# A change to a kernel

A Trainium2 kernel in Tile for eight cores. Each change is traced through the code before it is run; then its result is given, and at the end why.

## The inputs

From the reference program:

~~~python
kernel_name = 'mk_cond_seq_d1_seqx_r2_8a3083'
~~~

The reference program's inputs, by name, type and shape, before any split over the cores:

~~~text
x: bfloat16 [2, 2048, 512]
cond_1024: bfloat16 [2, 512]
L0_cond_g1: bfloat16 [512]
L0_cond_g2: bfloat16 [512]
L0_cond_w_qkv: bfloat16 [512, 1536]
L0_cond_b_qkv: bfloat16 [1536]
L0_cond_w_ao: bfloat16 [512, 512]
L0_cond_b_ao: bfloat16 [512]
L0_cond_w_fc: bfloat16 [512, 4096]
L0_cond_b_fc: bfloat16 [4096]
L0_cond_w_fo: bfloat16 [2048, 512]
L0_cond_b_fo: bfloat16 [512]
L0_cond_w_t1: bfloat16 [512, 1024]
L0_cond_b_t1: bfloat16 [1024]
L0_cond_w_t2: bfloat16 [512, 2048]
L0_cond_b_t2: bfloat16 [2048]
~~~

## The kernel

This version passes the check below.

~~~python
import numpy as np
import concourse.bass as bass
from concourse import mybir
from contextlib import ExitStack
F32 = mybir.dt.float32
F32R = mybir.dt.float32r
BF = mybir.dt.bfloat16
AF = mybir.ActivationFunctionType
ALU = mybir.AluOpType
AX = mybir.AxisListType
P = 128
T = 2048
D = 512
HD = 32
EPS = float(np.finfo(np.float32).eps)
SCALE = 1.0 / float(np.sqrt(HD))
PRE = "L0_cond_"
def input_shard_spec():
    return {"x": ("core_a", None, None), "cond_1024": ("core_a", None)}
def _rope_tables():
    inv = 1.0 / 10000.0 ** (np.arange(0, HD, 2, dtype=np.float32) / np.float32(HD))
    ang = inv[:, None].astype(np.float32) * np.arange(T, dtype=np.float32)[None, :]
    cos = np.repeat(np.cos(ang), 2, axis=0)
    sin = np.repeat(np.sin(ang), 2, axis=0)
    sin[0::2] *= -1.0
    tab = np.stack([np.tile(cos, (4, 1)), np.tile(sin, (4, 1))], axis=1)
    return np.ascontiguousarray(tab, np.float32)
def kernel(tc, ins, outs):
    with ExitStack() as es:
        _body(tc, ins, outs, es)
def _body(tc, ins, outs, es):
    nc = tc.nc
    w = {k[len(PRE):]: v for k, v in ins.items() if k.startswith(PRE)}
    x, cond, out = ins["x"], ins["cond_1024"], outs[0]
    tab_d = nc.inline_tensor(_rope_tables(), name="rope_tab")
    eye = np.eye(P, dtype=np.float32)
    cst_d = nc.inline_tensor(np.ascontiguousarray(np.stack([eye, eye[np.arange(P) ^ 1]], axis=1)), name="cst_tab")
    zk = np.zeros((33, T), np.float32)
    zk[0] = 1.0
    z_d = nc.inline_tensor(zk, name="z_tab")
    GROUPS = [list(range(8))]
    ET = mybir.EngineType
    s1p = es.enter_context(tc.tile_pool(name="s1p", bufs=3, space=bass.MemoryType.PSUM))
    fp = es.enter_context(tc.tile_pool(name="fp", bufs=1, space=bass.MemoryType.PSUM))
    s2p = es.enter_context(tc.tile_pool(name="s2p", bufs=3, space=bass.MemoryType.PSUM))
    accp = es.enter_context(tc.tile_pool(name="accp", bufs=1, space=bass.MemoryType.PSUM))
    keep = es.enter_context(tc.tile_pool(name="keep", bufs=1))
    def FB(shape=(P, 512), dt=F32, name="ft"):
        return fp.tile(list(shape), dt, tag="F", name=name)
    def S1B(shape=(P, 512), dt=F32, name="s1"):
        return s1p.tile(list(shape), dt, tag="S1", name=name)
    def S2B(shape=(P, 512), dt=F32, name="s2"):
        return s2p.tile(list(shape), dt, tag="S2", name=name)
    rot = [0]
    def R3(shape=(P, 512), dt=F32, name="r3"):
        rot[0] += 1
        return FB(shape, dt, name) if rot[0] % 4 == 0 else S1B(shape, dt, name)
    def R6(shape=(P, 512), dt=F32, name="r6"):
        rot[0] += 1
        return S2B(shape, dt, name) if rot[0] % 2 == 0 else S1B(shape, dt, name)
    ident = keep.tile([P, P], BF, name="ident")
    kA = [keep.tile([P, T], F32R, name=f"kA{i}") for i in range(2)]
    qA = keep.tile([P, 8, 512], F32R, name="qA")
    perm = keep.tile([P, P], F32R, name="perm")
    V = keep.tile([P, 16, 4, 33], BF, name="V")
    wfc = keep.tile([P, 4, 4096], BF, name="wfc")
    wao = keep.tile([P, 4, D], BF, name="wao")
    xown = keep.tile([P, 4, D], BF, name="xown")
    bao = keep.tile([P, D], BF, name="bao")
    vrow = keep.tile([P, P], BF, name="vrow")
    vecs = keep.tile([P, 72], F32, name="vecs")
    ab = keep.tile([P, 16], F32, name="ab")
    bfo = keep.tile([P, D], BF, name="bfo")
    bfc4 = keep.tile([P, P], BF, name="bfc4")
    id4 = keep.tile([P, 32], BF, name="id4")
    mh = keep.tile([P, 4], F32, name="mh")
    atp = es.enter_context(tc.tile_pool(name="atp", bufs=2))
    wk4 = es.enter_context(tc.tile_pool(name="wk4", bufs=4))
    wk5 = es.enter_context(tc.tile_pool(name="wk5", bufs=5))
    pro_es = ExitStack()
    pro = pro_es.enter_context(tc.tile_pool(name="pro", bufs=1))
    pro2 = pro_es.enter_context(tc.tile_pool(name="pro2", bufs=2))
    man = tc.manual_schedule(engines={ET.PE, ET.Activation, ET.DVE, ET.Pool})
    man.__enter__()
    cst = pro.tile([P, 2, P], F32, name="cst")
    xnat = pro.tile([P, 16, D], BF, tag="xn", name="xnat")
    wt1 = pro.tile([P, 4, 1024], BF, tag="wt1", name="wt1")
    wt2 = [pro.tile([P, 4, 1024], BF, tag="wt2", name="wt2a"), None]
    wraw = pro.tile([P, 4, 3, P], BF, name="wraw")
    brow = pro.tile([P, P], BF, name="brow")
    tab = pro.tile([P, 2, T], F32, name="tab")
    def row(ap):
        return ap.rearrange("(a p) -> a p", p=P)
    def xblk(b):
        nc.sync.dma_start(out=xnat[:, 4 * b:4 * b + 4, :], in_=x[0, b * 512:(b + 1) * 512, :].rearrange("(t p) d -> p t d", p=P))
    nc.vector.memset(vrow[:], 0.0)
    nc.vector.memset(brow[:], 0.0)
    xblk(0)
    nc.scalar.dma_start(out=vrow[0:4, :], in_=row(cond[0, :]))
    nc.gpsimd.dma_start(out=cst[:], in_=cst_d[:, :, :])
    xblk(1)
    nc.scalar.dma_start(out=vrow[4:12, :], in_=row(w["b_t1"][:]))
    xblk(2)
    nc.scalar.dma_start(out=vrow[12:28, :], in_=row(w["b_t2"][:]))
    nc.gpsimd.dma_start(out=vrow[28:32, :], in_=row(w["g1"][:]))
    nc.gpsimd.dma_start(out=vrow[32:36, :], in_=row(w["g2"][:]))
    nc.gpsimd.dma_start(out=vrow[36:68, :], in_=row(w["b_fc"][:]))
    pid = nc.sync.partition_id()
    hg = pid % 4
    nc.sync.dma_start(out=wt1[:], in_=w["w_t1"][:, :].rearrange("(a p) f -> p a f", p=P))
    xblk(3)
    nc.sync.dma_start(out=wt2[0][:], in_=w["w_t2"][:, 0:1024].rearrange("(a p) f -> p a f", p=P))
    nc.sync.dma_start(out=brow[0:3, :], in_=w["b_qkv"][:].rearrange("(c x) -> c x", c=3)[:, bass.ds(hg * 128, 128)])
    for c in range(3):
        nc.sync.dma_start(out=wraw[:, :, c, :],
                          in_=w["w_qkv"][:, bass.ds(hg * 128 + c * 512, 128)].rearrange("(a p) f -> p a f", p=P))
    for b in range(4):
        nc.sync.dma_start(out=tab[:, :, b * 512:(b + 1) * 512], in_=tab_d[:, :, b * 512:(b + 1) * 512])
    nc.sync.dma_start(out=xown[:], in_=x[0, :, :].rearrange("(c j p) d -> p c j d", j=4, p=P)[:, :, bass.ds(hg, 1), :].rearrange("p c o d -> p c (o d)"))
    nc.sync.dma_start(out=wao[:], in_=w["w_ao"][:, :].rearrange("(a p) f -> p a f", p=P))
    nc.sync.dma_start(out=bao[:], in_=w["b_ao"][:].rearrange("(o f) -> o f", o=1).partition_broadcast(P))
    nc.sync.dma_start(out=bfo[:], in_=w["b_fo"][:].rearrange("(o f) -> o f", o=1).partition_broadcast(P))
    for r0 in (32, 96):
        nc.sync.dma_start(out=qA[r0:r0 + 32, :, :].bitcast(F32), in_=z_d[1:33, 0:512].unsqueeze(1).to_broadcast([32, 8, 512]))
        for i in range(2):
            nc.sync.dma_start(out=kA[i][r0:r0 + 32, :].bitcast(F32), in_=z_d[0:32, :])
    nc.gpsimd.memset(mh[:], -0.5)
    nc.gpsimd.memset(V[:, :, :, 32:33], 1.0)
    mxs = []
    for i in range(2):
        t = keep.tile([P, 4, P], BF, name=f"mx{i}")
        nc.gpsimd.memset(t[:], 0.0)
        mxs.append(t)
    nc.vector.tensor_copy(out=ident[:], in_=cst[:, 0, :])
    nc.vector.tensor_copy(out=perm[:], in_=cst[:, 1, :])
    for i in range(4):
        for k in range(2):
            nc.vector.tensor_copy(out=id4[32 * i:32 * i + 32, 16 * k:16 * k + 16],
                                  in_=cst[32 * i:32 * i + 32, 0, 32 * i + 16 - 16 * k:32 * i + 32 - 16 * k])
    xT = pro.tile([P, 4, T], F32R, name="xT")
    ssq = pro.tile([P, 16], F32, name="ssq")
    rr = pro.tile([P, 16], F32, name="rr")
    rhi = pro.tile([P, 16], BF, name="rhi")
    rlo = pro.tile([P, 16], F32, name="rlo")
    sqj = pro.tile([P, D], BF, name="sqj")
    sqv = pro.tile([P, D], BF, name="sqv")
    def xn_stats(b):
        na = 4 * b + (2, 3, 3, 2)[b]
        for t in range(4 * b, na):
            nc.scalar.activation(sqj[:], xnat[:, t, :], AF.Square, scale=1.0 / float(np.sqrt(D)), accum_out=ssq[:, t:t + 1])
        for t in range(na, 4 * b + 4):
            nc.vector.tensor_tensor_reduce(out=sqv[:], in0=xnat[:, t, :], in1=xnat[:, t, :], scale=1.0 / D, scalar=0.0,
                                           op0=ALU.mult, op1=ALU.add, accum_out=ssq[:, t:t + 1])
        s = slice(4 * b, 4 * b + 4)
        nc.gpsimd.tensor_scalar_add(out=rr[:, s], in0=ssq[:, s], scalar1=EPS)
        nc.gpsimd.tensor_tensor(out=rr[:, s], in0=rr[:, s], in1=mh[:], op=ALU.pow)
    def xn_diag(b):
        s = slice(4 * b, 4 * b + 4)
        dg = pro2.tile([P, 4, 2, P], BF, tag=("ta", "ta", "tb", "tb")[b], name="dg")
        for t in range(4):
            nc.vector.tensor_scalar_mul(out=dg[:, t, 0, :], in0=ident[:], scalar1=rr[:, 4 * b + t:4 * b + t + 1])
        nc.vector.tensor_copy(out=rhi[:, s], in_=rr[:, s])
        nc.vector.tensor_tensor(out=rlo[:, s], in0=rr[:, s], in1=rhi[:, s], op=ALU.subtract)
        for t in range(4):
            nc.vector.tensor_scalar_mul(out=dg[:, t, 1, :], in0=ident[:], scalar1=rlo[:, 4 * b + t:4 * b + t + 1])
        return dg
    def xn_mm(b, dg, split):
        for a in range(4):
            pt = R6()
            for t in range(4):
                for i in range(2):
                    nc.tensor.matmul(pt[:, t * P:(t + 1) * P], lhsT=xnat[:, 4 * b + t, a * P:(a + 1) * P], rhs=dg[:, t, i, :],
                                     start=(t == 0 and i == 0), stop=(i == 1), skip_group_check=True)
            dst = xT[:, a, b * 512:(b + 1) * 512]
            if a != 1:
                nc.scalar.activation(dst, pt[:], AF.Copy)
            else:
                nc.vector.tensor_copy(out=dst, in_=pt[:])
    xn_stats(0)
    xn_stats(1)
    xn_stats(2)
    dg0 = xn_diag(0)
    dg1 = xn_diag(1)
    xn_mm(0, dg0, 0)
    xn_stats(3)
    vt = FB((P, P), BF, "vt")
    nc.tensor.transpose(vt[:], vrow[:], ident[:])
    nc.vector.tensor_copy(out=vecs[:], in_=vt[:, 0:72])
    condT = pro.tile([P, 4], BF, name="condT")
    nc.vector.tensor_copy(out=condT[:], in_=vecs[:, 0:4])
    dg2 = xn_diag(2)
    xn_mm(1, dg1, 1)
    t1 = FB((P, 8), F32, "t1")
    for o in range(8):
        for a in range(4):
            nc.tensor.matmul(t1[:, o:o + 1], lhsT=wt1[:, a, o * P:(o + 1) * P], rhs=condT[:, a:a + 1],
                             start=(o == 0 and a == 0), stop=(a == 3), skip_group_check=True)
    u = pro.tile([P, 8], F32, name="u")
    nc.vector.tensor_tensor(out=u[:], in0=t1[:], in1=vecs[:, 4:12], op=ALU.add)
    eg = pro.tile([P, 4], F32, name="eg")
    nc.scalar.activation(eg[:], u[:, 4:8], AF.Exp, scale=-1.0)
    nc.vector.tensor_scalar_add(out=eg[:], in0=eg[:], scalar1=1.0)
    sg = pro.tile([P, 4], F32, name="sg")
    nc.vector.reciprocal(out=sg[:], in_=eg[:])
    hid = pro.tile([P, 4], F32, name="hid")
    nc.vector.tensor_tensor(out=hid[:], in0=u[:, 0:4], in1=u[:, 4:8], op=ALU.mult)
    nc.vector.tensor_tensor(out=hid[:], in0=hid[:], in1=sg[:], op=ALU.mult)
    hl = pro.tile([P, 4, 2], BF, name="hl")
    nc.vector.tensor_copy(out=hl[:, :, 0], in_=hid[:])
    nc.vector.tensor_tensor(out=hl[:, :, 1], in0=hid[:], in1=hl[:, :, 0], op=ALU.subtract)
    xn_mm(2, dg2, 1)
    dg3 = xn_diag(3)
    tp = pro.tile([P, 16], F32, name="tp")
    def t2_mm(half, t2, os_):
        for o in os_:
            for a in range(4):
                nc.tensor.matmul(t2[:, o, :], lhsT=wt2[half][:, a, o * P:(o + 1) * P], rhs=hl[:, a, :],
                                 start=(o == 0 and a == 0), stop=(a == 3), skip_group_check=True)
    def t2_fin(half, t2):
        t2s = pro.tile([P, 8, 2], F32, name=f"t2s{half}")
        nc.vector.tensor_copy(out=t2s[:], in_=t2[:])
        hsl = slice(8 * half, 8 * half + 8)
        nc.vector.tensor_tensor(out=tp[:, hsl], in0=t2s[:, :, 0], in1=t2s[:, :, 1], op=ALU.add)
        nc.vector.tensor_tensor(out=tp[:, hsl], in0=tp[:, hsl], in1=vecs[:, 12 + 8 * half:20 + 8 * half], op=ALU.add)
        b0 = 8 * half
        nc.vector.scalar_tensor_tensor(out=ab[:, b0:b0 + 4], in0=tp[:, b0 + 4:b0 + 8], scalar=1.0,
                                       in1=vecs[:, 28 + 4 * half:32 + 4 * half], op0=ALU.add, op1=ALU.mult)
        nc.vector.tensor_copy(out=ab[:, b0 + 4:b0 + 8], in_=tp[:, b0:b0 + 4])
    t2 = FB((P, 8, 2), F32, "t2")
    t2_mm(0, t2, range(8))
    t2_fin(0, t2)
    wt2[1] = pro.tile([P, 4, 1024], BF, tag="wt2", name="wt2b")
    nc.sync.dma_start(out=wt2[1][:], in_=w["w_t2"][:, 1024:2048].rearrange("(a p) f -> p a f", p=P))
    wsc = pro.tile([P, 4, 3, P], F32R, name="wsc")
    for a in range(4):
        if a % 2 == 0:
            nc.scalar.activation(wsc[:, a, :, :], wraw[:, a, :, :], AF.Copy, scale=ab[:, a:a + 1])
        else:
            nc.vector.tensor_scalar_mul(out=wsc[:, a, :, :], in0=wraw[:, a, :, :], scalar1=ab[:, a:a + 1])
    sh2 = pro.tile([P, 4, 2], BF, name="sh2")
    nc.vector.tensor_copy(out=sh2[:, :, 0], in_=ab[:, 4:8])
    nc.vector.tensor_tensor(out=sh2[:, :, 1], in0=ab[:, 4:8], in1=sh2[:, :, 0], op=ALU.subtract)
    xn_mm(3, dg3, 1)
    bt = FB((P, P), BF, "bt")
    nc.tensor.transpose(bt[:], brow[:], ident[:])
    cqk = pro.tile([P, 3], F32, name="cqk")
    nc.vector.tensor_copy(out=cqk[:], in_=bt[:, 0:3])
    cps = FB((P, 3, 2), F32, "cps")
    for c in range(3):
        for a in range(4):
            nc.tensor.matmul(cps[:, c, :], lhsT=wraw[:, a, c, :], rhs=sh2[:, a, :], start=(c == 0 and a == 0), stop=(a == 3),
                             skip_group_check=True)
    nc.vector.tensor_tensor(out=cqk[:], in0=cps[:, :, 0], in1=cqk[:], op=ALU.add)
    nc.vector.tensor_tensor(out=cqk[:], in0=cps[:, :, 1], in1=cqk[:], op=ALU.add)
    qkT = pro.tile([P, 2, T], F32R, tag="xn", name="qkT")
    qT, kT = qkT[:, 0, :], qkT[:, 1, :]
    kqt = []
    def raw_half(ci, b, p, half):
        for a in (2 * half, 2 * half + 1):
            nc.tensor.matmul(p[:], lhsT=wsc[:, a, ci, :], rhs=xT[:, a, b * 512:(b + 1) * 512], start=(a == 0), stop=(a == 3))
    def raw(ci, b, p=None):
        if p is None:
            p = R3(name="raw")
            raw_half(ci, b, p, 0)
        raw_half(ci, b, p, 1)
        if ci == 0 and b:
            if not kqt:
                kqt.append(pro.tile([P, 3, 512], F32R, tag="wt1", name="kqt"))
            ks = kqt[0][:, b - 1, :]
        else:
            ks = pro2.tile([P, 512], F32R, name="ks")
        nc.scalar.activation(ks[:], p[:], AF.Identity, bias=cqk[:, ci:ci + 1])
        return ks
    def rope(ci, b, ks, fast, late=False):
        p = FB(name="rotp") if late else R3(name="rotp")
        nc.tensor.matmul(p[:], lhsT=perm[:], rhs=ks[:], start=True, stop=True)
        bs = slice(b * 512, (b + 1) * 512)
        dst = (qT, kT)[ci][:, bs]
        ta = pro2.tile([P, 512], F32, tag="ta", name="ta")
        tb = pro2.tile([P, 512], F32, tag="tb", name="tb")
        eng = nc.vector if fast else nc.gpsimd
        (nc.gpsimd if ci else eng).tensor_tensor(out=ta[:], in0=ks[:].bitcast(F32), in1=tab[:, 0, bs], op=ALU.mult)
        nc.vector.tensor_tensor(out=tb[:], in0=p[:], in1=tab[:, 1, bs], op=ALU.mult)
        eng.tensor_tensor(out=dst, in0=ta[:], in1=tb[:], op=ALU.add)
        for h in range(4):
            r0 = 64 * (h % 2)
            d2 = kA[h // 2][r0:r0 + 32, bs] if ci else qA[r0:r0 + 32, 2 * b + h // 2, :]
            nc.sync.dma_start(out=d2.bitcast(F32), in_=(qT, kT)[ci][32 * h:32 * h + 32, bs].bitcast(F32))
    def vraw(b):
        p = R3(name="raw")
        for a in range(4):
            nc.tensor.matmul(p[:], lhsT=wsc[:, a, 2, :], rhs=xT[:, a, b * 512:(b + 1) * 512], start=(a == 0), stop=(a == 3))
        vs = pro2.tile([P, 512], BF, name="vs")
        nc.scalar.activation(vs[:], p[:], AF.Identity, bias=cqk[:, 2:3])
        return vs
    def vtr(b, vs, R=None):
        p = (R or R3)((P, 4, P), BF, name="vtp")
        for t in range(4):
            nc.tensor.transpose(p[:, t, :], vs[:, t * P:(t + 1) * P], ident[:])
        nc.scalar.activation(V[:, 4 * b:4 * b + 4, :, 0:32], p[:].rearrange("p t (h d) -> p t h d", h=4), AF.Copy)
    units = [(c, hp) for c in range(4) for hp in range(2)]
    NU = len(units)
    NS = 16 * NU
    pms = {}
    def s1_mm(n, hi, ap, big=0):
        u, r = divmod(n, 16)
        c, hp = units[u]
        j, kc = divmod(r, 4)
        h = 2 * hp + hi
        col = c * 512 + j * P
        if big:
            r0 = 64 * hi
            r1 = r0 + big
            nc.tensor.matmul(ap, lhsT=qA[r0:r1, u, j * P:(j + 1) * P], rhs=kA[hp][r0:r1, kc * 512:(kc + 1) * 512],
                             start=True, stop=True, tile_position=(r0, 0))
            return
        nc.tensor.matmul(ap, lhsT=qT[32 * h:32 * h + 32, col:col + P],
                         rhs=kT[32 * h:32 * h + 32, kc * 512:(kc + 1) * 512], start=True, stop=True, tile_position=(32 * h, 0))
    def s1_red(n, hi, t):
        u, r = divmod(n, 16)
        j, kc = divmod(r, 4)
        if u not in pms:
            pms[u] = wk4.tile([P, 4, 4, 2], F32, name="pm")
        pm = pms[u]
        if hi is None:
            nc.vector.tensor_reduce(out=pm[:, j, kc, :], in_=t[:], axis=AX.X, op=ALU.max)
        else:
            nc.vector.tensor_reduce(out=pm[:, j, kc, hi:hi + 1], in_=t[:], axis=AX.X, op=ALU.max)
    def mx_make(u):
        hp = units[u][1]
        mxv = mxs[hp][:, :, :].rearrange("p j (h d) -> p j h d", d=64)[:, :, :, 32]
        nc.vector.tensor_reduce(out=mxv, in_=pms[u][:].rearrange("p j k h -> p j h k"), axis=AX.X, op=ALU.max)
    def mt_make(u):
        hp = units[u][1]
        tpm = S1B((P, 4, P), BF, "tpm")
        for j in range(4):
            nc.tensor.transpose(tpm[:, j, :], mxs[hp][:, j, :], ident[:])
        nc.vector.tensor_scalar_mul(out=qA[32:33, u, :], in0=tpm[32:33, :, :].rearrange("p a b -> p (a b)"), scalar1=-1.0)
        nc.scalar.activation(qA[96:97, u, :], tpm[96:97, :, :].rearrange("p a b -> p (a b)"), AF.Copy, scale=-1.0)
    def s1_pre(j, kc, u=0):
        n = 16 * u + 4 * j + kc
        ts = [R6(), R6()]
        for hi in range(2):
            s1_mm(n, hi, ts[hi][:])
        for hi in range(2):
            s1_red(n, hi, ts[hi])
    kq = raw(0, 0)
    k0 = raw(1, 0)
    rope(0, 0, kq, True)
    k1 = raw(1, 1)
    rope(1, 0, k0, True)
    k2 = raw(1, 2)
    rope(1, 1, k1, False)
    s1_pre(0, 0)
    s1_pre(1, 0)
    k3 = raw(1, 3)
    rope(1, 2, k2, False)
    s1_pre(2, 0)
    s1_pre(3, 0)
    rope(1, 3, k3, False)
    vs = None
    for kc in range(1, 4):
        for j in range(4):
            s1_pre(j, kc)
            if j == 0:
                vs = vraw(kc - 1)
            if j == 2:
                vtr(kc - 1, vs)
    mx_make(0)
    s1_pre(0, 0, 1)
    kqs = {1: raw(0, 1)}
    s1_pre(0, 1, 1)
    mt_make(0)
    s1_pre(0, 2, 1)
    s1_pre(0, 3, 1)
    s1_pre(1, 0, 1)
    for i in range(4):
        nc.sync.dma_start(out=bfc4[32 * i:32 * i + 32, :], in_=row(w["b_fc"][:]))
    for a in range(4):
        nc.sync.dma_start(out=wfc[:, a, :], in_=w["w_fc"][a * P:(a + 1) * P, :])
    now = [0]
    later = []
    later2 = []
    r1x = []
    def bias_mm(pf, f, rg, start):
        rs_ = slice(32 * rg, 32 * rg + 32)
        sel = id4[rs_, :].rearrange("k (g n) -> k g n", g=2)[:, :, 2 * f:2 * f + 2].unsqueeze(3).to_broadcast([32, 2, 2, P])
        nc.tensor.matmul(pf[:], lhsT=bfc4[rs_, :], rhs=sel, start=start, stop=False, skip_group_check=True, tile_position=(32 * rg, 0))
    def fbias(rg):
        for pf, f in r1x:
            bias_mm(pf, f, rg, False)
        r1x.clear()
    def flush():
        fs = later2 + later
        later2.clear()
        later.clear()
        for fn in fs:
            fn()
    pools = {}
    def ffn_steps(c, recv):
        wk = pools["wk"]
        wfo = pools["wfo"]
        def FT(shape=(P, 512), dt=F32, name="ft"):
            if now[0] < NS + 2:
                return FB(shape, dt, name)
            rot[0] += 1
            i = rot[0] % 7
            if i == 6:
                return FB(shape, dt, name)
            return S1B(shape, dt, name) if i % 2 else S2B(shape, dt, name)
        xb = pools["xb"]
        loc = wk.tile([P, 4, P], BF, name="loc")
        nc.gpsimd.tensor_copy(out=loc[:], in_=recv[:, bass.ds(goff, 4), :])
        yield now[0] + 7
        pt = FT((P, 4, P), BF, "ptr")
        for a in range(4):
            nc.tensor.transpose(pt[:, a, :], loc[:, a, :], ident[:])
        at = wk.tile([P, 4, P], BF, name="at")
        nc.scalar.activation(at[:], pt[:], AF.Copy)
        yield now[0] + 2
        pp = FT((P, D), F32, "pp")
        for a in range(4):
            heavy[0] = 1
            nc.tensor.matmul(pp[:], lhsT=at[:, a, :], rhs=wao[:, a, :], start=(a == 0), stop=(a == 3))
            if a == 1:
                yield now[0] + 1
        x2 = wk.tile([P, D], F32, name="x2")
        nc.vector.tensor_tensor(out=x2[:], in0=pp[:], in1=xb[:, c, :], op=ALU.add)
        junk = wk.tile([P, D], BF, name="junk")
        ss = wk.tile([P, 1], F32, name="ss")
        yield now[0] + 1
        nc.scalar.activation(junk[:], x2[:], AF.Square, scale=1.0 / float(np.sqrt(D)), accum_out=ss[:])
        rs = wk.tile([P, 1], F32, name="rs")
        nc.gpsimd.tensor_scalar_add(out=ss[:], in0=ss[:], scalar1=EPS)
        nc.gpsimd.tensor_tensor(out=rs[:], in0=ss[:], in1=mh[:, 0:1], op=ALU.pow)
        z = wk.tile([P, D], BF, name="z")
        later.append(lambda: later2.append(lambda: nc.vector.tensor_scalar_mul(out=z[:], in0=x2[:], scalar1=rs[:])))
        x2b = wk.tile([P, D], F32, name="x2b")
        nc.gpsimd.tensor_tensor(out=x2b[:], in0=x2[:], in1=bfo[:], op=ALU.add)
        yield now[0] + 4
        pz = FT((P, 4, P), BF, "pz")
        for a in range(4):
            nc.tensor.transpose(pz[:, a, :], z[:, a * P:(a + 1) * P], ident[:])
        hT = wk.tile([P, 4, P], BF, name="hT")
        for a in range(4):
            nc.vector.tensor_scalar(out=hT[:, a, :], in0=pz[:, a, :], scalar1=ab[:, 8 + a:9 + a], scalar2=ab[:, 12 + a:13 + a],
                                    op0=ALU.mult, op1=ALU.add)
        yield now[0] + 2
        yT = wk.tile([P, 16, P], BF, name="yT")
        for f in range(8):
            pf = FT((P, 4, P), F32, "pf")
            tail = now[0] >= NS + 2
            for gate in range(2):
                heavy[0] = 1
                for i in range(2):
                    col = (1 - gate) * 2048 + (2 * f + i) * P
                    if tail:
                        nc.tensor.matmul(pf[:, 2 * gate + i, :], lhsT=vrow[:], rhs=ident[:, 36 + col // P:37 + col // P].to_broadcast([P, P]),
                                         start=(i == 0 and gate == 0), stop=False, skip_group_check=True)
                    for a in range(4):
                        nc.tensor.matmul(pf[:, 2 * gate + i, :], lhsT=wfc[:, a, col:col + P], rhs=hT[:, a, :],
                                         start=(not tail and i == 0 and gate == 0 and a == 0), stop=(a == 3), skip_group_check=True)
                if gate == 0:
                    if not tail:
                        r1x.append((pf, f))
                    yield now[0] + 1
            th = wk.tile([P, 2, P], F32, name="th")
            vv = wk.tile([P, 2, P], F32, name="vv")
            yo_ = yT[:, 2 * f:2 * f + 2, :]
            if tail:
                nc.scalar.activation(th[:], pf[:, 0:2, :], AF.Tanh, scale=0.5)
                nc.vector.scalar_tensor_tensor(out=vv[:], in0=th[:], scalar=1.0, in1=pf[:, 0:2, :], op0=ALU.add, op1=ALU.mult)
                nc.vector.scalar_tensor_tensor(out=yo_, in0=vv[:], scalar=0.5, in1=pf[:, 2:4, :], op0=ALU.mult, op1=ALU.mult)
            else:
                gu = wk.tile([P, 4, P], F32, name="gu")
                nc.scalar.activation(gu[:], pf[:], AF.Copy)
                def finish_y(th=th, vv=vv, gu=gu, yo_=yo_):
                    nc.scalar.activation(th[:], gu[:, 0:2, :], AF.Tanh, scale=0.5)
                    nc.gpsimd.tensor_tensor(out=vv[:], in0=gu[:, 0:2, :], in1=gu[:, 2:4, :], op=ALU.mult)
                    nc.gpsimd.tensor_scalar(out=th[:], in0=th[:], scalar1=0.5, scalar2=0.5, op0=ALU.mult, op1=ALU.add)
                    nc.gpsimd.tensor_tensor(out=yo_, in0=vv[:], in1=th[:], op=ALU.mult)
                later.append(finish_y)
            yield now[0] + (1 if f < 7 else 3)
        po = FT((P, D), F32, "po")
        for n in range(16):
            heavy[0] = 1
            nc.tensor.matmul(po[:], lhsT=yT[:, n, :], rhs=wfo[:, n, :], start=(n == 0), stop=(n == 15))
            if n % 2 == 1 and n < 15:
                yield now[0] + 1
        yo = wk.tile([P, D], BF, name="yo")
        nc.vector.tensor_tensor(out=yo[:], in0=po[:], in1=x2b[:], op=ALU.add)
        allo = pools["late"].tile([P, 8, D], BF, name="allo")
        with tc.collective(replica_groups=GROUPS, shared_outs=[allo[:]], sems=1) as cc:
            inc = cc.remote_dma_broadcast_einops(allo[:], yo[:], remote_sem=cc.sems[0], repeat="R p f -> S p R f")
            cc.wait_inc(cc.sems[0], inc, acquire=[allo[:]])
        for b in range(2):
            nc.sync.dma_start(out=out[b, c * 512:(c + 1) * 512, :].rearrange("(j p) d -> p j d", p=P), in_=allo[:, 4 * b:4 * b + 4, :])
    def ffn_tail(c, recv):
        wk = pools["wk"]
        wfo = pools["wfo"]
        xb = pools["xb"]
        k = [0]
        def FT(shape=(P, 512), dt=F32, name="ft"):
            k[0] += 1
            return S1B(shape, dt, name) if k[0] % 2 else S2B(shape, dt, name)
        loc = wk.tile([P, 4, P], BF, name="loc")
        nc.gpsimd.tensor_copy(out=loc[:], in_=recv[:, bass.ds(goff, 4), :])
        yield now[0] + 9
        pt = FT((P, 4, P), BF, "ptr")
        for a in range(4):
            nc.tensor.transpose(pt[:, a, :], loc[:, a, :], ident[:])
        at = wk.tile([P, 4, P], BF, name="at")
        nc.scalar.activation(at[:, 0:2, :], pt[:, 0:2, :], AF.Copy)
        nc.vector.tensor_copy(out=at[:, 2:4, :], in_=pt[:, 2:4, :])
        yield now[0] + 2
        pp = FT((P, D), F32, "pp")
        for a in range(4):
            nc.tensor.matmul(pp[:], lhsT=at[:, a, :], rhs=wao[:, a, :], start=(a == 0), stop=(a == 3))
        x2 = wk.tile([P, D], F32, name="x2")
        nc.vector.tensor_tensor(out=x2[:], in0=pp[:], in1=xb[:, c, :], op=ALU.add)
        junk = wk.tile([P, D], F32, name="junkf")
        ss = wk.tile([P, 1], F32, name="ss")
        nc.vector.tensor_tensor_reduce(out=junk[:], in0=x2[:], in1=x2[:], scale=1.0 / D, scalar=EPS,
                                       op0=ALU.mult, op1=ALU.add, accum_out=ss[:])
        rs = wk.tile([P, 1], F32, name="rs")
        nc.gpsimd.tensor_tensor(out=rs[:], in0=ss[:], in1=mh[:, 0:1], op=ALU.pow)
        z = wk.tile([P, D], BF, name="z")
        nc.vector.tensor_scalar_mul(out=z[:], in0=x2[:], scalar1=rs[:])
        x2b = wk.tile([P, D], F32, name="x2b")
        nc.gpsimd.tensor_tensor(out=x2b[:], in0=x2[:], in1=bfo[:], op=ALU.add)
        yield now[0] + 6
        pz = FT((P, 4, P), BF, "pz")
        for a in range(4):
            nc.tensor.transpose(pz[:, a, :], z[:, a * P:(a + 1) * P], ident[:])
        hT = wk.tile([P, 4, P], BF, name="hT")
        for a in range(4):
            if a < 2:
                nc.vector.tensor_scalar(out=hT[:, a, :], in0=pz[:, a, :], scalar1=ab[:, 8 + a:9 + a], scalar2=ab[:, 12 + a:13 + a],
                                        op0=ALU.mult, op1=ALU.add)
            else:
                nc.scalar.activation(hT[:, a, :], pz[:, a, :], AF.Identity, scale=ab[:, 8 + a:9 + a], bias=ab[:, 12 + a:13 + a])
        yield now[0] + 2
        while len(bg) > 1:
            yield -1
        yT = wk.tile([P, 16, P], BF, name="yT")
        po = FB((P, D), F32, "po")
        pfs = {}
        def fo(f):
            for n in (2 * f, 2 * f + 1):
                nc.tensor.matmul(po[:], lhsT=yT[:, n, :], rhs=wfo[:, n, :], start=(n == 0), stop=(n == 15))
        for f in range(8):
            if f % 4 == 0:
                for i in range(4):
                    pfs[f + i] = FT((P, 4, P), F32, "pf")
                    bias_mm(pfs[f + i], f + i, i, True)
            pf = pfs[f]
            for gate in range(2):
                for i in range(2):
                    col = (1 - gate) * 2048 + (2 * f + i) * P
                    for a in range(4):
                        nc.tensor.matmul(pf[:, 2 * gate + i, :], lhsT=wfc[:, a, col:col + P], rhs=hT[:, a, :],
                                         start=False, stop=(a == 3), skip_group_check=True)
            th = wk.tile([P, 2, P], F32, name="th")
            vv = wk.tile([P, 2, P], F32, name="vv")
            nc.scalar.activation(th[:], pf[:, 0:2, :], AF.Tanh, scale=0.5)
            nc.vector.scalar_tensor_tensor(out=vv[:], in0=th[:], scalar=1.0, in1=pf[:, 0:2, :], op0=ALU.add, op1=ALU.mult)
            nc.vector.scalar_tensor_tensor(out=yT[:, 2 * f:2 * f + 2, :], in0=vv[:], scalar=0.5, in1=pf[:, 2:4, :], op0=ALU.mult, op1=ALU.mult)
            if f >= 2:
                fo(f - 2)
        fo(6)
        fo(7)
        yo = wk.tile([P, D], BF, name="yo")
        nc.vector.tensor_tensor(out=yo[:], in0=po[:], in1=x2b[:], op=ALU.add)
        allo = pools["late"].tile([P, 8, D], BF, name="allo")
        with tc.collective(replica_groups=GROUPS, shared_outs=[allo[:]], sems=1) as cc:
            inc = cc.remote_dma_broadcast_einops(allo[:], yo[:], remote_sem=cc.sems[0], repeat="R p f -> S p R f")
            cc.wait_inc(cc.sems[0], inc, acquire=[allo[:]])
        for b in range(2):
            (nc.sync, nc.scalar)[b].dma_start(out=out[b, c * 512:(c + 1) * 512, :].rearrange("(j p) d -> p j d", p=P),
                                              in_=allo[:, 4 * b:4 * b + 4, :])
    def late_pro():
        rope(0, 1, kqs[1], False, True)
        yield now[0] + 1
        p = FB(name="raw")
        raw_half(2, 3, p, 0)
        yield now[0] + 1
        raw_half(2, 3, p, 1)
        vs = pro2.tile([P, 512], BF, name="vs")
        nc.scalar.activation(vs[:], p[:], AF.Identity, bias=cqk[:, 2:3])
        yield now[0] + 2
        vtr(3, vs, FB)
        for b in (2, 3):
            yield now[0] + 1
            p = FB(name="raw")
            raw_half(0, b, p, 0)
            yield now[0] + 1
            ks = raw(0, b, p)
            yield now[0] + 1
            rope(0, b, ks, False, True)
        t2 = FB((P, 8, 2), F32, "t2")
        for q in range(4):
            yield now[0] + 1
            t2_mm(1, t2, range(2 * q, 2 * q + 2))
        t2_fin(1, t2)
    bg = [[late_pro(), 0]]
    heavy = [0]
    def bg_step():
        heavy[0] = 0
        for e in (list(bg) if now[0] < NS else list(reversed(bg))):
            if e[1] > now[0]:
                continue
            try:
                e[1] = next(e[0])
                if e[1] < 0:
                    e[1] = now[0] + 1
                    continue
            except StopIteration:
                bg.remove(e)
                if "wk" not in pools:
                    pro_es.close()
                    wk = es.enter_context(tc.tile_pool(name="wk", bufs=2, reuse_waits="tile"))
                    late = es.enter_context(tc.tile_pool(name="late", bufs=1, reuse_waits="tile"))
                    wfo = late.tile([P, 16, D], BF, name="wfo")
                    for a in range(4):
                        nc.sync.dma_start(out=wfo[:, 4 * a:4 * a + 4, :],
                                          in_=w["w_fo"][a * 512:(a + 1) * 512, :].rearrange("(c p) f -> p c f", p=P))
                    xb = late.tile([P, 4, D], F32, name="xb")
                    for c in range(4):
                        nc.gpsimd.tensor_tensor(out=xb[:, c, :], in0=xown[:, c, :], in1=bao[:], op=ALU.add)
                    pools.update(wk=wk, late=late, wfo=wfo, xb=xb)
            return
    gp_pid = nc.gpsimd.partition_id()
    goff = (gp_pid // 4) * 4
    pes = {}
    accs = {}
    sends = {}
    def pv(g):
        u, kt = divmod(g, 16)
        c, hp = units[u]
        if kt == 0:
            accs[u] = accp.tile([P, 8, 33], F32, name="acc")
        acc = accs[u]
        pe = pes.pop(g)
        for hi in range(2):
            for j in range(4):
                nc.tensor.matmul(acc[:, hi * 4 + j, :], lhsT=pe[:, hi, j * P:(j + 1) * P], rhs=V[:, kt, 2 * hp + hi, :],
                                 start=(kt == 0 and hi == 0 and j == 0), stop=(kt == 15), skip_group_check=True)
        if kt < 15:
            return
        if hp == 0:
            sends[c] = atp.tile([P, 8, P], BF, name="send")
        send = sends[c]
        rc = atp.tile([P, 8, 1], F32, name="rc")
        nc.vector.reciprocal(out=rc[:], in_=acc[:, :, 32:33])
        for hi in range(2):
            h = 2 * hp + hi
            nc.vector.tensor_tensor(out=send[:, 0:4, 32 * h:32 * h + 32], in0=acc[:, 4 * hi:4 * hi + 4, 0:32],
                                    in1=rc[:, 4 * hi:4 * hi + 4, :].to_broadcast([P, 4, 32]), op=ALU.mult)
        if hp == 1:
            nc.gpsimd.tensor_copy(out=send[:, 4:8, :], in_=send[:, 0:4, :])
            recv = atp.tile([P, 8, P], BF, name="recv")
            with tc.collective(replica_groups=GROUPS, shared_outs=[recv[:]], sems=1) as cc:
                inc = cc.remote_dma_broadcast_einops(recv[:], send[:], remote_sem=cc.sems[0], rearrange="R P S F -> S P R F")
                cc.wait_inc(cc.sems[0], inc, acquire=[recv[:]])
            bg.append([(ffn_tail if c == 3 else ffn_steps)(c, recv), now[0]])
    sched = {g: [] for g in range(NS)}
    for n in range(21, NS):
        sched[n - 21] += [(n, 0), (n, 1)]
    s2t = {}
    def smm(g, hi):
        u, kt = divmod(g, 16)
        c, hp = units[u]
        r0 = 64 * hi
        i = 2 * g + hi
        t = s2t[g, hi] = S2B()
        nc.tensor.matmul(t[:], lhsT=kA[hp][r0:r0 + 64, kt * P:(kt + 1) * P], rhs=qA[r0:r0 + 64, u, :],
                         start=True, stop=True, tile_position=(r0, 0))
    for g in range(NS):
        now[0] = g
        u, kt = divmod(g, 16)
        c, hp = units[u]
        ns = sched[g]
        reds = []
        big = 32 if r1x else 64
        def s1_go(n, hi):
            t = S1B()
            s1_mm(n, hi, t[:], big)
            reds.append((n, hi, t))
        smm(g, 0)
        smm(g, 1)
        for e in ns[:2]:
            s1_go(*e)
        fbias(1)
        for e in ns[2:]:
            s1_go(*e)
        s2 = [s2t.pop((g, 0)), s2t.pop((g, 1))]
        pe = wk5.tile([P, 2, 512], BF, name="pe")
        for hi in range(2):
            nc.scalar.activation(pe[:, hi, :], s2[hi][:], AF.Exp, scale=SCALE)
        pes[g] = pe
        flush()
        for r in reds:
            s1_red(*r)
        if kt == 12 and u + 1 < NU:
            mx_make(u + 1)
        if g >= 2 and (g - 2) % 16 != 0:
            if (g - 3) % 16 == 0:
                pv(g - 3)
            pv(g - 2)
        if kt == 14 and u + 1 < NU:
            mt_make(u + 1)
        bg_step()
    for g in (NS - 2, NS - 1):
        now[0] = g + 2
        fbias(0)
        flush()
        pv(g)
        bg_step()
    while bg or later or later2:
        now[0] += 1
        fbias(0)
        flush()
        bg_step()
    man.__exit__(None, None, None)
~~~

## The check

Each version is built for the chip and then run in the instruction-level simulator with its race detector on. The run must end, and the outputs must be finite and agree with the reference within bounds. A version can fail by a data race, a semaphore race, a deadlock, NaN or inf, wrong values, a read of memory that it has not written, or a refusal by the build. The simulator fills memory that was never written with NaN and refuses most reads of bytes that still belong to an earlier tile. Tile gives a tile its slot at its first write; tiles of one tag take their slots in the order in which the code first writes them, while other ready work may be reordered; a deadlock over slots is found when the kernel is built. The race detector takes semaphore waits and drains, with what follows from them, as order. Queue order serves between TensorE's matmuls and transposes, except in the row-tile case below; on another engine it does not order a compute instruction's write after an earlier compute instruction's read, whatever the distance. It also counts as data races, when nothing orders them, two engines on one PSUM bank and 32-partition quadrant, reads included; two matmuls from different row tiles of one tiling mode into one bank and quadrant; and two Pool instructions in which different Q7 cores both read or both write the same 16 partitions, the cores being counted from each operand's start partition. A wait on an engine's compute instruction covers its earlier compute instructions. Most reads of SBUF or PSUM bytes last written under another tensor's name are refused, padding included.

## Change 1, to the kernel above

~~~diff
--- before.py
+++ after.py
@@ -73,6 +73,7 @@
     bfo = keep.tile([P, D], BF, name="bfo")
     bfc4 = keep.tile([P, P], BF, name="bfc4")
     id4 = keep.tile([P, 32], BF, name="id4")
+    idz = keep.tile([P, 32], BF, name="idz")
     mh = keep.tile([P, 4], F32, name="mh")
     atp = es.enter_context(tc.tile_pool(name="atp", bufs=2))
     wk4 = es.enter_context(tc.tile_pool(name="wk4", bufs=4))
@@ -137,6 +138,9 @@
         for k in range(2):
             nc.vector.tensor_copy(out=id4[32 * i:32 * i + 32, 16 * k:16 * k + 16],
                                   in_=cst[32 * i:32 * i + 32, 0, 32 * i + 16 - 16 * k:32 * i + 32 - 16 * k])
+    nc.gpsimd.memset(idz[:], 0.0)
+    for i in (0, 64):
+        nc.gpsimd.tensor_copy(out=idz[i:i + 32, :], in_=id4[i:i + 32, :])
     xT = pro.tile([P, 4, T], F32R, name="xT")
     ssq = pro.tile([P, 16], F32, name="ssq")
     rr = pro.tile([P, 16], F32, name="rr")
@@ -335,7 +339,7 @@
         tpm = S1B((P, 4, P), BF, "tpm")
         for j in range(4):
             nc.tensor.transpose(tpm[:, j, :], mxs[hp][:, j, :], ident[:])
-        nc.vector.tensor_scalar_mul(out=qA[32:33, u, :], in0=tpm[32:33, :, :].rearrange("p a b -> p (a b)"), scalar1=-1.0)
+        nc.scalar.activation(qA[32:33, u, :], tpm[32:33, :, :].rearrange("p a b -> p (a b)"), AF.Copy, scale=-1.0)
         nc.scalar.activation(qA[96:97, u, :], tpm[96:97, :, :].rearrange("p a b -> p (a b)"), AF.Copy, scale=-1.0)
     def s1_pre(j, kc, u=0):
         n = 16 * u + 4 * j + kc
@@ -386,9 +390,13 @@
         rs_ = slice(32 * rg, 32 * rg + 32)
         sel = id4[rs_, :].rearrange("k (g n) -> k g n", g=2)[:, :, 2 * f:2 * f + 2].unsqueeze(3).to_broadcast([32, 2, 2, P])
         nc.tensor.matmul(pf[:], lhsT=bfc4[rs_, :], rhs=sel, start=start, stop=False, skip_group_check=True, tile_position=(32 * rg, 0))
-    def fbias(rg):
+    def fbias():
         for pf, f in r1x:
-            bias_mm(pf, f, rg, False)
+            for g in range(2):
+                rs_ = slice(64 * g, 64 * g + 64)
+                sel = idz[rs_, 16 * g + 2 * f:16 * g + 2 * f + 2].unsqueeze(2).to_broadcast([64, 2, P])
+                nc.tensor.matmul(pf[:, 2 * g:2 * g + 2, :], lhsT=bfc4[rs_, :], rhs=sel, start=False, stop=False, skip_group_check=True,
+                                 tile_position=(64 * g, 0))
         r1x.clear()
     def flush():
         fs = later2 + later
@@ -681,7 +689,7 @@
         c, hp = units[u]
         ns = sched[g]
         reds = []
-        big = 32 if r1x else 64
+        big = 64
         def s1_go(n, hi):
             t = S1B()
             s1_mm(n, hi, t[:], big)
@@ -690,7 +698,7 @@
         smm(g, 1)
         for e in ns[:2]:
             s1_go(*e)
-        fbias(1)
+        fbias()
         for e in ns[2:]:
             s1_go(*e)
         s2 = [s2t.pop((g, 0)), s2t.pop((g, 1))]
@@ -712,13 +720,13 @@
         bg_step()
     for g in (NS - 2, NS - 1):
         now[0] = g + 2
-        fbias(0)
+        fbias()
         flush()
         pv(g)
         bg_step()
     while bg or later or later2:
         now[0] += 1
-        fbias(0)
+        fbias()
         flush()
         bg_step()
     man.__exit__(None, None, None)
~~~

### Trace

1. Hunks in order.
   - `keep` gains `idz` [P, 32] BF, 64 bytes per partition, under its own tag.
   - A Pool memset of `idz` and two Pool copies from `id4` (rows 0:32 and 64:96) are added.
   - In `mt_make`, the write of `qA[32:33, u, :]` moves from VectorE to ScalarE. It reads quadrant 1 of the `tpm` bank (tag S1).
   - `fbias` loses its argument. It now issues two K=64 matmuls per `pf`, one into columns 0:2 and one into 2:4, with `tile_position=(64 * g, 0)`. It reads `bfc4` and `idz`.
   - `big` is constantly 64, which reaches `s1_mm`.
   - Three call sites become `fbias()`.

2. `idz` contents. The memset covers [128, 32]. The copies run for i in (0, 64), so rows 0:32 and 64:96 hold `id4` and rows 32:64 and 96:128 hold zero. `id4` comes from six-line VectorE code just above: for k=0 the source columns are 32i+16 to 32i+32, so `id4[32i+p, m]` is 1 where p = 16+m. For k=1 the source columns are 32i to 32i+16, so column 16+m is 1 where p = m. Every byte of `idz` is written under its own name before PE reads it, and bf16 starts at 64-byte rows are aligned. Both Pool operands are SBUF, which Pool may access.

3. Could the memset and the copies race on Pool? For the memset, core k writes partitions 16k to 16k+15. For the copy at start 64, cores counted from the start partition give core 0 on 64:80 and core 1 on 80:96, where the memset used cores 4 and 5. Both write the same partitions with different cores. The Trainium skill's GPSIMD page states that program order does not order the Q7 cores against each other, so a wait on the memset's completion is required. Tile tracks the write-after-write on `idz` and generates semaphores, but whether it emits one for this Pool-to-Pool pair is not shown in the printed lines. The copies do wait on VectorE for `id4`, which says nothing of the memset. This stays open as a possible race only.

4. `mt_make`. ScalarE now writes `qA[32:33, u, :]` and `qA[96:97, u, :]`, both reading `tpm` after the four transposes. Input and output partitions agree (32 with 32, 96 with 96), with 512 elements each. The function is `AF.Copy` with scale -1.0, the form already used on row 96, so the value is the negated maximum as before. `qA` is F32R and the source is BF in PSUM, where a narrow read is legal. Two engines used to read this bank; now one does. The reader in `smm` of unit u+1 starts at kt 0 of that unit, and the dependency is a tracked tile access. It closes.

5. `big = 64`. In `s1_mm`, `r1 = r0 + 64`, so rows r0:r0+64 of `qA` and `kA` enter, with the extra rows 32 to 63 of each half. For unit u = 1 at g = 0, n = 21, j = 1, the `qA` row 32 of that unit is either the z_d zero or the negated maximum; `kA` row 32 holds 1.0 from `zk[0]`. Does a stage-1 score ever include a maximum that is already stored? `mt_make(u+1)` runs at kt 14 of unit u, that is g = 16u+14. Stage 1 of n occurs at g = n-21, so the last tile of unit u+1 (n = 16u+31) is at g = 16u+10, before `mx_make` at kt 12. The extra rows therefore contribute zero. The passing code takes 64 whenever `r1x` is empty, so both sizes give the same score. This closes.

6. Values of `fbias`. For g=0: rows 0:64, `idz[0:64, 2f:2f+2]`. Row 16+2f+i is 1 in column 2f+i, so the output is `bfc4` row 16+2f+i, the bias of columns 2048 + (2f+i)·128. `col` for gate 0 is `(1 - 0) * 2048 + (2 * f + i) * P`, so it agrees. For g=1: rows 64:128, columns 16+2f onward; local row 2f+i is 1, giving the bias at (2f+i)·128, which is gate 1's column. Rows 32:64 and 96:128 of `bfc4` are filled by the four DMAs from `b_fc` and multiply zeros. For f=7 the last column is 16+14+2 = 32, inside `idz`. The operands are [64, 128] and [64, 2, 128]; the output is [128, 2, 128]. Values are right when the writes do not collide.

7. Accumulation bits. For `pf` in `ffn_steps` away from the tail, the gate-0 matmul with i=0, a=0 has `start=True`, clearing the bank on all quadrants. Gate 0 then fills columns 0:2, `r1x.append((pf, f))` runs, and the generator yields. `fbias` next adds to 0:2 (bits set) and overwrites 2:4 (bits clear); gate 1 then accumulates onto 2:4. The arithmetic is sound.

8. Bank and row tile of the two new matmuls. `pf` is `FT((P, 4, P), F32, "pf")`, 4·128·4 = 2048 bytes, exactly one bank. Before NS+2 it is the single `fp` slot. The g=0 matmul writes `pf[:, 0:2, :]`, bytes 0 to 1023, from row tile (0,0) with 64 rows. The g=1 matmul writes `pf[:, 2:4, :]`, bytes 1024 to 2047 of the same bank, from row tile (64,0) with 64 rows. Both cover all 128 partitions, so all four quadrants. Do disjoint columns keep them apart? The Trainium skill's PSUM page states that different row tiles may not access one PSUM bank at the same time, that two such TensorE writes in one tiling mode raise a collision, and that software must synchronise them; the address is irrelevant.

9. Is there anything between them? The loop body is `for g in range(2):` with one matmul each, issued back to back on the PE queue. Queue order does not serve across row tiles by the check's text. The second matmul depends on nothing produced by another engine after the first; `idz` and `bfc4` were settled long before. Tile orders two TensorE instructions by queue only, leaving different row tiles to the author. No wait separates the pair, so the suspicion is followed to a failure.

10. Is the path reached? Sends occur when hp == 1 and kt == 15, so unit 1's `pv(31)` runs at g = 34 (34-3 = 31). `ffn_steps(0, recv)` joins `bg` and runs once `late_pro` has finished; `late_pro` needs only some tens of steps. The eight f passes of that generator each append to `r1x` when `now[0] < NS + 2` = 130. So `fbias` executes the pair repeatedly in the main loop, first for chunk 0, f = 0.

11. Neighbouring cases. The old `bias_mm` in `fbias` used one 32-row tile over all four column groups, and its neighbours into `pf` are full-array matmuls, a different mode. `smm` and `s1_go` pairs at rows 0 and 64 write separate tiles, hence separate banks. `ffn_tail` still calls `bias_mm` with one row group per `pf`. Only the new pair shares a bank.

12. Weighing. The certain fault is the pair in step 8, met on every run of a middle FFN chunk. The Pool overlap in step 3 would be earlier but is only possible, and it falls in the same class. Values, bits, space and shapes closed. The forecast is a data race: two row tiles of the 64-row mode writing one PSUM bank and quadrant with nothing ordering them.

Verdict before the run: it fails with a data race (chance of passing: 4 in 100).

### Result

The version failed with a data race.

~~~text
concourse.bass_interp.WorkerRaceCondition: Worker process crashed during simulation: 1 (exit code 1), 2 (exit code 1), 3 (exit code 1), 4 (exit code 1), 5 (exit code 1), 6 (exit code 1), 7 (exit code 1), 8 (exit code 1)
Worker 1 raised bass_rust.PsumBankConflict: PSUM bank conflict (core 0): PE WRITE(pf_2093) and the earlier PE WRITE(pf_2093) both use PSUM bank 3, partitions 0-31, and nothing orders them: the earlier instruction is PE instruction #1656 and engine PE is only synchronized with PE instructions through #1633. PSUM collision: two Tensor Engine matmuls from different row tiles (stationary operands at SBUF partitions 0 and 64, tiling mode 64x128) write the same PSUM bank quadrant (partitions 0-127 and 0-127) without ordering. The PE array runs different row tiles of one tiling mode concurrently; on  [cut]
Prior Instruction I-2110 :  PE Matmult out=[dt.float32@pf_2093_set:[[512, 128], [1, 256]]] in=[dt.bfloat16@idz_125_set:[[32, 64], [1, 2], [0, 128]], dt.bfloat16@bfc4_123_set:[[128, 64], [1, 128]]] start_tensor_calc=False stop_tensor_calc=False tile_size=(64, 128) tile_position=(0, 0) ldweights=False  layer=timed_kernel
Current Instruction I-2111 :  PE Matmult out=[dt.float32@pf_2093_set+256:[[512, 128], [1, 256]]] in=[dt.bfloat16@idz_125_set+2064:[[32, 64], [1, 2], [0, 128]], dt.bfloat16@bfc4_123_set+8192:[[128, 64], [1, 128]]] start_tensor_calc=False stop_tensor_calc=False tile_size=(64, 128) tile_position=(64, 0) ldweights=False  layer=timed_kernel
Prior Instruction Traceback:
File "kernel.py", line 30, in kernel
_body(tc, ins, outs, es)
File "kernel.py", line 701, in _body
fbias()
File "kernel.py", line 398, in fbias
nc.tensor.matmul(pf[:, 2 * g:2 * g + 2, :], lhsT=bfc4[rs_, :], rhs=sel, start=False, stop=False, skip_group_check=True,
~~~

## Trying a fix

Steps 8 and 9 found it: I-2110 and I-2111 are the `g` = 0 and 1 matmuls on `pf_2093`, bank 3, positions (0, 0) and (64, 0). The repair needs one row tile per `pf`; `idz[0:64, :]` already selects all four column groups, keeping K=64.

~~~diff
--- before.py
+++ after.py
@@ -393,9 +393,7 @@
     def fbias():
         for pf, f in r1x:
-            for g in range(2):
-                rs_ = slice(64 * g, 64 * g + 64)
-                sel = idz[rs_, 16 * g + 2 * f:16 * g + 2 * f + 2].unsqueeze(2).to_broadcast([64, 2, P])
-                nc.tensor.matmul(pf[:, 2 * g:2 * g + 2, :], lhsT=bfc4[rs_, :], rhs=sel, start=False, stop=False, skip_group_check=True,
-                                 tile_position=(64 * g, 0))
+            sel = idz[0:64, :].rearrange("k (g n) -> k g n", g=2)[:, :, 2 * f:2 * f + 2].unsqueeze(3).to_broadcast([64, 2, 2, P])
+            nc.tensor.matmul(pf[:], lhsT=bfc4[0:64, :], rhs=sel, start=False, stop=False, skip_group_check=True,
+                             tile_position=(0, 0))
         r1x.clear()
     def flush():
~~~

One matmul now writes all 512 columns of the `pf` bank from row tile (0, 0), so no second row tile meets it. Rows 0:32 of `bfc4` hold all 32 bias rows; rows 32:64 meet zeros in `idz`. Space is unchanged. The copy into `idz[64:96, :]` stays but is unread. The remaining risk is a later fault hidden by the first, such as one around constant `big` or the ScalarE write of `qA`; both looked sound. Chance of passing: 91 in 100.

The patched version passed the check.

The run confirms that one 64-row tile removes the collision; it was not run on a chip. The patch cures the fault, adds no wait and keeps the K=64 mode. The try's "The repair needs one row tile per `pf`" is too strict: separate banks, or a wait between the two matmuls, would also meet the rule. `idz[64:96, :]` is written but no longer read, so the loop `for i in (0, 64):` could be cut to its first case. The constant `big`, the ScalarE write and the Pool lines passed only together, so none is proven alone.

## Why change 1 failed

The rule is the Trainium skill's, from its PSUM page: matmuls from different row tiles of one tiling mode may not write one bank and quadrant unordered. Before the change, `fbias(rg)` gave each `pf` a single row tile for all four column groups. A chip would be harmed: the same page reports a measured collision, error 1004, for such writes from four fp32 columns per matmul.

The trace in hindsight. The forecast was right, by the right cause. Steps 8 and 9 decided it.

Step 2 is false in "six-line VectorE code just above": the `id4` loop is four printed lines.

Step 10 is false in "runs at g = 34 (34-3 = 31)": the `pv(g - 3)` call serves only the kt 0 step of a unit, so `pv(31)` runs as `pv(g - 2)` at g = 33, and g = 34 issues no `pv` at all. It is also false in "some tens of steps": following its yields, `late_pro` starts at g = 0 and ends at g = 14. Its conclusion that the path is reached is unaffected.

Step 3 left a possible Pool race open. The patched version keeps the memset and both copies and passed, so the check accepts them. Step 5's `big = 64` also stands there.

To carry over. When matmuls of one tiling mode use different row tiles, check whether their outputs share a PSUM bank and quadrant, whatever their columns, and if so whether anything beyond queue order, such as a wait, orders them.
